# A change to a kernel

A Trainium2 kernel in raw Bass. Each change is traced through the code before it is run; then its result is given, and at the end why.

## The inputs

From the reference program:

~~~python
kernel_name = 'mk_decoder_preln_d1_seqx_r4_41ae4d'
~~~

The reference program's inputs, by name, type and shape:

~~~text
x: float32 [8, 512, 256]
ctx_1024: float32 [8, 64, 256]
mask_SxS2_ik1: int32 [512, 64]
L0_attn_w_q: float32 [16, 64, 256]
L0_attn_w_k: float32 [16, 64, 256]
L0_attn_w_v: float32 [16, 64, 256]
L0_attn_w_o: float32 [1024, 256]
L0_xattn_Wq: float32 [256, 256]
L0_xattn_bq: float32 [256]
L0_xattn_Wk: float32 [256, 256]
L0_xattn_bk: float32 [256]
L0_xattn_Wv: float32 [256, 256]
L0_xattn_bv: float32 [256]
L0_ffn_w1_w: float32 [1024, 256]
L0_ffn_w1_s: float32 [1024]
L0_ffn_w2_w: float32 [1024, 256]
L0_ffn_w2_s: float32 [1024]
L0_ffn_h1_w: float32 [1024, 1024]
L0_ffn_h1_s: float32 [1024]
L0_ffn_h2_w: float32 [1024, 1024]
L0_ffn_h2_s: float32 [1024]
L0_ffn_w3_w: float32 [256, 1024]
L0_ffn_w3_s: float32 [256]
~~~

## The kernel

This version passes the check below. Parts that the changes do not touch are left out, as marked.

~~~python
import concourse.bass as bass
from concourse import mybir
from contextlib import ExitStack
B, T, C, H = 8, 512, 256, 16
NT = 4
NEG = -1e30
EPS = 1e-5
NG, NP = B * H, B * H // 2
FIRST_BYTE = 16512
class Waits:
    def __init__(self, e):
        self.e, self.at = e, {}
    def wait_ge(self, sem, n):
        if n > self.at.get(sem.name, 0):
            self.at[sem.name] = n
            self.e.wait_ge(sem, n)
HEAD = {
    "PE": """
        idle.0 rows.0.0 rows.0.1 idle.1 v.0 k.0 q.0 k.1 v.1 v.2 S.0.3 S.0.2 S.0.1 q.1 v.3 S.1.3 S.1.2 k.2 T.0.2
        v.4 T.0.1 T.0.0 S.1.1 q.2 k.3 AV.0.0 AV.0.1 S.2.3 T.1.2 S.2.2 q.3 T.1.1 S.2.1 T.1.0 k.4 q.4 v.5 S.3.3
        S.3.2 AV.1.0 AV.1.1 T.2.0 T.2.2 v.6 v.7 T.2.1 S.3.1 AV.2.0 S.4.3 AV.2.1 O.1 T.3.2 S.4.2 T.3.0 S.4.1
        T.3.1 k.5 q.5 AV.3.0 AV.3.1 O.2 S.5.3 S.5.2 T.4.2 T.4.0 k.6 rows.1.0 T.4.1 S.5.1 AV.4.0 rows.1.1 q.6
# ... lines 23 to 53 left out
BATCH = {
# ... lines 55 to 100 left out
TAIL = {
# ... lines 102 to 112 left out
    "ACT": """
# ... lines 114 to 133 left out
        fh.12 silu.0.5 fh.13 fh.14 big.12 hh.0.5 silu.0.6 silu.0.7 fh.15 hh.0.6 hh.0.7 fh.16 big.13 big.14""",
    "DVE": """
        ql.54 ys.52.0 lsum.0.0 ys.52.1 vl.56 pl.53.2.0 os.51 r.53.0 m.54.3.0 pl.53.2.1 m.54.2.0 m.54.2.1
        m.54.3.1 kl.55 lnorm.0.0 pl.53.1.1 os.52 r.54.2 vl.57 pl.53.1.0 m.54.0.1 m.54.1.0 ql.55 m.54.0.0
# ... lines 138 to 174 left out
def steps(text):
    return [(k, *map(int, a)) for k, *a in (t.split(".") for t in text.split())]
def batch(engine, c):
    out = []
    for t in BATCH[engine].split():
        kind, lag, *a = t.split(":")
        if kind in ("ls", "lc", "rs", "ln0", "ln2", "tt2", "rows", "rows_high", "rows_low"):
            n, end = c + int(lag), B
        else:
            n, end = 8 * c + 6 + int(lag), NP + (kind in ("O", "os"))
        if n < end:
            out.append((kind, n, *map(int, a)))
    return out
BY_BLOCK = 2
SUM_AT = {2: "sumld", 3: "sums", 5: "sumst", 6: "sumlook"}
LAST_SUMS = {0: ("sums", 6), 1: ("sumst", 6), 2: ("sumlook", 6), 3: ("sumld", 7), 4: ("sums", 7), 5: ("sumst", 7), 6: ("sumlook", 7)}
def later():
    ln = ("lsum", "lpow", "lnorm")
    def xs(b):
        return [(f"xs{k}", b) for k in range(1, 5)] + [("xe", b), ("xr", b)]
    def xt(b, which):
        return [(k, b, which, j) for k in ("xt", "xth", "xtl")[b >= BY_BLOCK:] for j in range(2)]
    def norm(b, which):
        return [(k, b, which) for k in ln] + [("tv" if which else "tt", b)] * (b >= BY_BLOCK)
    def xpt(b):
        return [("xpt", b), ("xph", b), ("xpl", b)]
    def xo(b):
        return [(k, b, tt) for k in ("xo", "xoa") for tt in range(2)] + [("xst", b)] + norm(b, 1)
    def also(b, at):
        n = b + 1
        out = []
        if n < B:
# ... lines 207 to 211 left out
            if at == ("h", 0):
                out.append(("xload2", n))
            if at == ("h", first + 1):
                out += xs(n)
# ... lines 216 to 221 left out
        if at == ("h", 7) and b + 2 < B:
            out += norm(b + 2, 0) + [("td", b + 2)]
            if b + 3 < B:
                out.append(("xload", b + 3))
        return out
    o = [("s3",), ("xload", 2)]
    o.insert(0, ("xst", 0))
    look = 0
    for b in range(B):
        if b:
            for m in range(8):
# ... lines 233 to 235 left out
                if b == B - 1 and m in (3, 5):
                    o.append(("w3", m // 2 - 1))
                if b < 4 and m == 0:
                    o.append(("sumcp", b - 1))
                if (b, m) == (6, 5):
                    o.append(("sumld", 6))
                if b == B - 1 and m == 5:
                    o += [("src", 0, "11"), ("wld", 0)]
            o += [("hh", b, 7), ("hl", b, 7)] + also(b, ("w", 7))
        if b == B - 1:
            loads = [("src", 0, "21"), ("src", 0, "12"), ("wld", 1), ("src", 0, "22"), ("wld", 2), ("wld", 3), None, ("wld", 4)]
        for m in range(8):
            if (b, m) == (0, 0):
# ... lines 249 to 252 left out
                o += [("h", 0, 3), ("ft", 0), ("fm", 0), ("gelu", 0, 3), ("hst", 0, 3)] + also(0, ("h", 3))
            else:
                o += [(k, b, m) for k in ("h", "gelu", "hst")] + also(b, ("h", m))
            if b == 0 and m == 2:
                o.append(("flag", 0))
            if 0 < b < 6 and m < 2:
                o.append(("look", 2 * b - 2 + m))
            if (0 < b < 6 and m == 0) or (b < 5 and m == 2):
                o.append(("lookld", look))
                look += 1
            if b < 6 and m in SUM_AT:
                o.append((SUM_AT[m], b))
            if b == 6 and m in LAST_SUMS:
                o.append(LAST_SUMS[m])
            if b == B - 1:
                o += [("flag", 1)] * (m == 0) + [("ft", 1), ("fm", 1)] * (m == 2)
            if b == B - 1:
                o += [loads[m]] * (loads[m] is not None)
                if 1 < m < 6:
                    o += [(k, 0, 0, m - 2) for k in ("oh", "ol")]
                if m == 6:
                    o += [("tsum", 0, j, k) for j in range(3) for k in range(4)]
    o.append(("use", 1))
    o += [("wld", 5), ("wld", 6)]
    for p in range(B // 2):
        o += pair(p)
    return o
PRODUCTS = 7
def pair(p):
    o = []
    last = p == B // 2 - 1
    def after(i, m):
        if i == 0:
            return [("s1", p, m)]
        if i == 1:
            return [("c11", p, m)]
        return [(("u2", "u3", "c21", "c22", "c12")[i - 2], p, m)]
    def split(p, q, m):
        return [("ge", p, q, m)] * (q > 0) + [("Gh", p, q, m), ("Gl", p, q, m)]
    for i in range(PRODUCTS):
        new = (p, i + 1) if i < PRODUCTS - 1 else (p + 1, 0)
        for m in range(4):
            o.append(("prod", p, i, m))
            if new[0] < B // 2:
                o += [("oh", *new, m), ("ol", *new, m)]
            if m:
                o += after(i, m - 1)
            if i == 0 and p:
                o += split(p - 1, 3, m)
            if i in (2, 3) and m % 2:
                o += split(p, 0, 2 * (i - 2) + m // 2)
            if i in (5, 6):
                o += split(p, i - 4, m)
            if last and i == 6 and m > 1:
                o += split(p, 3, m - 2)
            if p and (i, m) in ((1, 1), (3, 2)):
                b = 2 * p - 2 + i // 2
                o += [("of", b), ("xg", b + 2)]
            if last and (i, m) == (6, 2):
                o.append(("of", 2 * p))
        o += after(i, 3)
        if p and i < 2:
            o.append(("go", p - 1, 2 + i))
        if i in (3, 5):
            o.append(("go", p, i // 4))
        if i == 0:
            o += [("tsum", p, 3, k) for k in range(4)]
        if (p, i) == (0, 2):
            o += [("xg", 0), ("xg", 1)]
        if 2 <= i <= 5 and not last:
            o.append(("src", p + 1, ("11", "12", "22", "21")[i - 2]))
        if i == 5 and not last:
            o += [("tsum", p + 1, j, k) for j in range(3) for k in range(4)]
    if last:
        o += split(p, 3, 2) + split(p, 3, 3) + [("go", p, 2), ("go", p, 3), ("of", 2 * p + 1)]
    return o
LOOP = range(6)
ORDER = {engine: steps(HEAD[engine]) + [i for c in LOOP for i in batch(engine, c)] + steps(TAIL[engine])
         for engine in BATCH}
for _engine in ORDER:
    ORDER[_engine] += later()
def counted(engine, *kinds):
    seq = [i for i in ORDER[engine] if i[0] in kinds]
    return {i[1:] if len(kinds) == 1 else i: n + 1 for n, i in enumerate(seq)}
def program(nc, A, out):
    RMAX = bass.bass_isa.ReduceOp.max
    f32, f32r, i32 = mybir.dt.float32, mybir.dt.float32r, mybir.dt.int32
    ACT, ALU, AX = mybir.ActivationFunctionType, mybir.AluOpType, mybir.AxisListType
    root = ExitStack()
    x1_d = nc.dram_tensor("x1_scratch", (B, T, C), f32, kind="Internal").ap()
    x2_d = nc.dram_tensor("x2_scratch", (B, T, C), f32, kind="Internal").ap()
    xt_d = nc.dram_tensor("xt_scratch", (B, 4, 128, 256), f32, kind="Internal").ap()
    xa_d = nc.dram_tensor("xa_scratch", (B, 4, 128, 256), f32, kind="Internal").ap()
    ws_d = nc.dram_tensor("ws_scratch", (7, 128, 2048), f32, kind="Internal").ap()
    h_d = nc.dram_tensor("h_scratch", (B, 8, 128, T), f32, kind="Internal").ap()
# ... lines 348 to 351 left out
    def sem(name):
        return root.enter_context(nc.semaphore(name))
    def at(kb, name, shape, dt=f32):
        return nc.alloc_sbuf_tensor_at(name, shape, dt, offset=FIRST_BYTE + round(1024 * kb))
    psum = [root.enter_context(nc.psum_tensor(f"bank{i}", [128, 512], f32)) for i in range(8)]
# ... lines 357 to 366 left out
    L = 1.65625
# ... lines 368 to 377 left out
    PT = at(L + 128, "PT", [128, 2, 2, 1280], f32r)
# ... lines 379 to 418 left out
    opb = [at(L + k, f"op{i}", [128, 4, 2, 512], f32r) for i, k in enumerate((0, 172))]
    srcb = [at(L + k, f"src{i}", [128, 4, 512]) for i, k in enumerate((64, 16, 24, 72, 80))]
    wset = [at(L + k, f"ws{i}", [128, 4, 4, 128], f32r) for i, k in enumerate((108, 198, 148, 156, 128, 136, 164))]
    sA = at(L + 188, "sA", [128, 4, 512])
    uB = at(L + 48, "uB", [128, 4, 512])
    G = [at(L + k, f"G{i}", [128, 2, 512], f32r) for i, k in enumerate((32, 36, 40, 44, 56, 60, 144, 122))]
# ... lines 425 to 447 left out
    OFF = {0: 0, 1: 512, 3: 896, 2: 1024}
    POFF = {3: 0, 2: 512, 1: 896, 0: 1152}
    S_COLS = {3: (0, 512), 2: (0, 384), 1: (0, 256), 0: (256, 384)}
    def part(w, i, c, a, b):
        return w[:, i, c, a:b] if c is not None else w[:, i, :, a:b]
    stage = [Pb[0][:, 0, 0:512], Pb[0][:, 0, 512:1024], Pb[0][:, 1, 0:1024], Pb[1][:, 0, 0:1024], Pb[1][:, 1, 0:768]]
    stage += [x[:, :, :].rearrange("p t c -> p (t c)") for x in xb[1:3]]
    apieces = []
    for name, W, scale, c, a, b, k in (
# ... lines 457 to 462 left out
        t = stage[k].rearrange("p (k f) -> p k f", k=2) if c is None else stage[k][:, 0:b - a]
        apieces.append((src, part(W, 0, c, a, b), part(W, 1, c, a, b), scale, t, k))
    for c in range(2):
        cs = slice(c * 1024, c * 1024 + 1024)
        apieces.append((A["wo"][:, cs], flat(Wo, 0)[:, cs], flat(Wo, 1)[:, cs], 1.0, stage[5 + c], 5 + c))
    again = {7: 3, 8: 5, 9: 6}
    K_W, Q_W, V_W, O_W = (1, 5), (2, 7), (3, 8), 10
    STAGED = {(0, 0): 2, (0, 1): 3, (1, 0): 8, (1, 1): 5}
    banks, earlier = {}, {}
    user, turn = [None] * 8, 0
    for item in ORDER["PE"]:
# ... lines 474 to 477 left out
        elif item[0] in ("S", "T"):
            use, turn = (turn % 8, (turn + 1) % 8), turn + 2
        elif item[0] in ("rows", "k", "q", "v", "AV", "O", "xk", "xf", "xc", "xv", "xs", "xsr", "xpt", "xt", "xo", "ft", "g", "u", "h"):
# ... lines 481 to 483 left out
        banks[item] = [psum[k] for k in use]
        earlier[item] = [user[k] for k in use if user[k] is not None]
        for j, k in enumerate(use):
            user[k] = (item, j)
# ... lines 488 to 497 left out
        if kind in ("k", "q"):
# ... lines 499 to 515 left out
        if kind in ("xs", "xsr"):
# ... lines 517 to 536 left out
    def claim(w, item):
        for before, j in earlier[item]:
            w.wait_ge(*read_done(before, j))
        return banks[item]
    def keep_warm(e, out, n):
        for _ in range(n):
            e.transpose(out[:, 0:128], ident[:, :], ident[:, :])
    def xT_done(b):
        return 2 * b + 2
    def at_S(P, i):
        return 3 * P + 4 - max(i, 1)
    T_at, hi_at, plo_at = counted("PE", "T"), counted("ACT", "ph"), counted("DVE", "pl")
    max_at, exp_at, norm_at = counted("DVE", "m"), counted("ACT", "e"), counted("POOL", "n")
    def P_tile(P, i, a):
        return Pb[P % 2][:, a, POFF[i]:POFF[i] + 128 * (i + 1)]
    def PT_part(k, u, h):
        if u < 2:
            return PT[:, u, k, 0:1024].rearrange("p (b r) -> p b r", r=128)[:, :, 64 * h:64 * h + 64]
        return PT[:, :, k, 1024:1280].rearrange("p a (b r) -> p a b r", r=128)[:, :, :, 64 * h:64 * h + 64]
    def T_part(P, u, h):
        if u < 2:
            return banks["T", P, u][h][:, :].rearrange("p (b r) -> p b r", r=64)
        return banks["T", P, u][h][:, 0:256].rearrange("p (a b r) -> p a b r", a=2, r=64)
    def rows_from(b, j):
        if b < BY_BLOCK:
            return bank["rows", b, j][:, :]
        return xn[:, :, :].rearrange("p t c -> p (t c)").rearrange("p (a k t i) -> p k a t i", a=4, k=2, t=NT)[:, j]
    def rows_to(b, k, j):
        x = XTb[b % 2][:, k, j, :]
        return x if b < BY_BLOCK else x.rearrange("p (t a i) -> p a t i", t=NT, a=4)
    def pe_attention(e, w):
        def mm3(dst, whi, wlo, xhi, xlo, first, last):
            e.matmul(dst, whi, xhi, start=first, stop=False)
            e.matmul(dst, whi, xlo, start=False, stop=False)
            return e.matmul(dst, wlo, xhi, start=False, stop=last)
        def idle_work(k):
            w.wait_ge(s_const, 2)
            for n in range((24, 0)[k]):
                e.transpose(psum[3][:, 0:128], ident[:, :], ident[:, :])
            for n in range((20, 30)[k]):
                for a in range(2):
                    e.transpose(psum[2 + a][:, 128:192], ident[own[a], :], ident[own[a], own[a]])
        def rows(b, j):
            out, = claim(w, ("rows", b, j))
            w.wait_ge(s_const, 2)
            w.wait_ge(s_xnorm, b + 1)
            for t in range(NT):
                m = e.transpose(out[:, t * 128:t * 128 + 128], xn[:, t, j * 128:j * 128 + 128], ident[:, :])
            m.then_inc(s_xnT, 1)
        def project(P, kind):
            b, fs = P // 8, slice(P % 8 * 128, P % 8 * 128 + 128)
            W, X = (Wk if kind == "k" else Wq), XTb[b % 2]
            out, = claim(w, (kind, P))
            w.wait_ge(s_alo, (K_W if kind == "k" else Q_W)[P > 1])
            w.wait_ge(s_xlo, xT_done(b))
            for c in range(2):
                m = mm3(out[:, :], W[:, 0, c, fs], W[:, 1, c, fs], X[:, 0, c, :], X[:, 1, c, :], c == 0, c == 1)
            m.then_inc(s_qk, 1)
        def values(n):
            Hf, t = divmod(n, 4)
            b, hh = divmod(Hf, 2)
            X = XTb[b % 2]
            out, = claim(w, ("v", n))
            ts, fs = slice(t * 128, t * 128 + 128), slice(hh * 512, hh * 512 + 512)
            w.wait_ge(s_alo, V_W[hh])
            w.wait_ge(s_xlo, xT_done(b))
            for c in range(2):
                m = mm3(out[:, :], X[:, 0, c, ts], X[:, 1, c, ts], Wv[:, 0, c, fs], Wv[:, 1, c, fs], c == 0, c == 1)
            m.then_inc(s_v, 1)
        def scores(P, i0):
            Q, K = Qb[P % 2], Kb[P % 2]
            out = claim(w, ("S", P, i0))
            w.wait_ge(s_qklo, 2 * P + 2)
            for i in ((1, 0) if i0 == 1 else (i0,)):
                qs, at = slice(i * 128, i * 128 + 128), slice(*S_COLS[i])
                for k, (x, y) in enumerate(((0, 0), (0, 1), (1, 0))):
                    for a in range(2):
                        m = e.matmul(out[a][:, at], Q[own[a], x, qs], K[own[a], y, 0:128 * (i + 1)], start=k == 0,
                                     stop=k == 2)
            m.then_inc(s_S, 1)
        def transposes(P, u):
            out, col = claim(w, ("T", P, u)), 0
            for a in ((u,) if u < 2 else (0, 1)):
                for j in ((0, 1, 3) if u < 2 else (2,)):
                    for i in range(j, 4):
                        w.wait_ge(s_norm, norm_at[P, i, a])
                        for h in range(2):
                            m = e.transpose(out[h][:, col:col + 64], P_tile(P, i, a)[own[h], j * 128:j * 128 + 128],
                                            ident[own[h], own[h]])
                        col += 64
            m.then_inc(s_T, 1)
        def weighted(P, a):
            V = Vb[P // 4 % 2]
# ... lines 630 to 641 left out
        def out_product(L):
            Qr, tt = divmod(L - 1, 2)
            out, = claim(w, ("O", L))
            w.wait_ge(s_alo, O_W)
            w.wait_ge(s_ylo, 2 * Qr + 2)
            for t in (2 * tt, 2 * tt + 1):
                o, ts = out[:, t % 2 * 256:t % 2 * 256 + 256], slice(t * 128, t * 128 + 128)
                for i in range(2):
                    P = 2 * Qr + i
                    Y = Yb[P % 4]
                    m = mm3(o, Y[:, 0, ts], Y[:, 1, ts], Wo[:, 0, P % 8, :], Wo[:, 1, P % 8, :], i == 0, i == 1)
            m.then_inc(s_o, 1)
# ... lines 654 to 656 left out
        def copy(dst, src, scale=1.0):
            return e.activation(dst, src, ACT.Copy, scale=scale)
        def piece(j):
            src, hi, lo, scale, tile, k = apieces[j]
            w.wait_ge(s_ald[k], 32 if j in again else 16)
            copy(hi, tile, scale).then_inc(s_ahi, 1)
        def rows_high(b, j):
            w.wait_ge(s_xnT, 2 * b + j + 1)
            copy(rows_to(b, 0, j), rows_from(b, j)).then_inc(s_xhi, 1)
        def kq_high(P, kind):
            w.wait_ge(s_qk, 2 * P + 1 + (kind == "q"))
            w.wait_ge(s_S, 3 * (P - 1))
            copy((Kb if kind == "k" else Qb)[P % 2][:, 0, :], bank[kind, P][:, :]).then_inc(s_qkhi, 1)
        def v_high(n):
            Hf, t = divmod(n, 4)
            w.wait_ge(s_v, n + 1)
            w.wait_ge(s_av, 8 * (Hf - 1))
            v4 = Vb[Hf % 2][:, t, :, :].rearrange("p q (s d) -> p q s d", d=64)
            src = bank["v", n][:, :].rearrange("p (q a d) -> p q a d", q=4, a=2)
            copy(v4[:, :, 0:4:3, :], src).then_inc(s_vhi, 1)
        def y_other(P, a):
            g = 2 * P + a
            w.wait_ge(s_av, g + 1)
            w.wait_ge(s_y, g - 1)
            copy(ytmp[own[a], :], bank["AV", P, a][own[1 - a], :]).then_inc(s_ytmp, 1)
        def exp(P, i, a):
            p, st_, k = P_tile(P, i, a), stats[P % 4], 2 * (3 - i) + a
            w.wait_ge(s_max, max_at[P, i, a])
            e.activation(p, p, ACT.Exp, bias=st_[:, k:k + 1], scale=-1.0,
                         accum_out=st_[:, 8 + k:9 + k]).then_inc(s_exp, 1)
        def pt_high(P, u, h):
            w.wait_ge(s_T, T_at[P, u])
            w.wait_ge(s_av, 2 * P + (u - 1 if u < 2 else 0))
            copy(PT_part(0, u, h), T_part(P, u, h)).then_inc(s_pthi, 1)
        return {"wh": piece, "rows_high": rows_high, "kh": lambda P: kq_high(P, "k"), "qh": lambda P: kq_high(P, "q"),
                "vh": v_high, "yo": y_other, "e": exp, "ph": pt_high}
    def dve_attention(e, w):
        def minus(dst, a, b):
            return e.tensor_tensor(dst, a, b.bitcast(f32), ALU.subtract)
        def piece(j):
            src, hi, lo, scale, tile, k = apieces[j]
            w.wait_ge(s_ahi, j + 1)
            if scale != 1.0:
                m = e.scalar_tensor_tensor(lo, tile, scale, hi.bitcast(f32), ALU.mult, ALU.subtract)
            else:
                m = minus(lo, tile, hi)
            m.then_inc(s_alo, 1)
        def first_sums():
            w.wait_ge(s_x0, 16)
            for t in range(2):
                e.bn_stats(small[:, t, 0:6], xb[0][:, t, :])
        def ln_sums(b):
            w.wait_ge(s_xnorm, b)
            w.wait_ge(s_xld[b % 3], 16 * (b // 3 + 1))
            for t in range(0 if b else 2, NT):
                m = e.bn_stats(small[:, t, 0:6], xb[b % 3][:, t, :])
            m.then_inc(s_ln, 1)
        def ln_scale(b):
            w.wait_ge(s_ln, 3 * b + 1)
            for t in range(NT):
                m = e.bn_aggr(small[:, t, 6:8], small[:, t, 0:6])
            m.then_inc(s_ln, 1)
            w.wait_ge(s_ln, 3 * b + 2)
            e.tensor_scalar(small[:, :, 8:9], small[:, :, 7:8], EPS, None, ALU.add).then_inc(s_ln, 1)
        def ln_norm(b, t0):
            w.wait_ge(s_rstd, b + 1)
            w.wait_ge(s_xnT, 2 * min(b, BY_BLOCK))
            w.wait_ge(s_xlo, 2 * b)
            for t in (t0, t0 + 1):
                m = e.tensor_scalar(xn[:, t, :], xb[b % 3][:, t, :], small[:, t, 6:7], small[:, t, 8:9],
                                    ALU.subtract, ALU.mult)
            if t0:
                m.then_inc(s_xnorm, 1)
        def rows_low(b, j):
            w.wait_ge(s_xhi, 2 * b + j + 1)
            minus(rows_to(b, 1, j), rows_from(b, j), rows_to(b, 0, j)).then_inc(s_xlo, 1)
        def blocks(b, q):
            w.wait_ge(s_xnorm, b + 1)
            w.wait_ge(s_x1st[b % 2], 16 * (b // 2))
            x = xn[:, :, :].rearrange("p t (k q j) -> p q k t j", k=2, q=4)[:, q]
            y = xb[(b + 1) % 3][:, q, :].rearrange("p (k t j) -> p k t j", k=2, t=NT)
            e.transpose(y, x).then_inc(s_xnt, 1)
        def kq_low(P, kind):
            T1 = (Kb if kind == "k" else Qb)[P % 2]
            w.wait_ge(s_qkhi, 2 * P + 1 + (kind == "q"))
            minus(T1[:, 1, :], bank[kind, P][:, :], T1[:, 0, :]).then_inc(s_qklo, 1)
        def v_low(n):
            Hf, t = divmod(n, 4)
            w.wait_ge(s_vhi, n + 1)
            v4 = Vb[Hf % 2][:, t, :, :].rearrange("p q (s d) -> p q s d", d=64)
            src = bank["v", n][:, :].rearrange("p (q a d) -> p q a d", q=4, a=2)
            minus(v4[:, :, 1:3, :], src, v4[:, :, 0:4:3, :]).then_inc(s_vlo, 1)
        def y_sum(P, a):
            w.wait_ge(s_ytmp, 2 * P + a + 1)
            w.wait_ge(s_ylo, P)
            e.tensor_tensor(Yf[own[a], :], bank["AV", P, a][own[a], :], ytmp[own[a], :], ALU.add).then_inc(s_y, 1)
        def out_sum(L):
            Qr, tt = divmod(L - 1, 2)
            b = Qr // 4
            xt = xb[b % 3][:, 2 * tt:2 * tt + 2, :].rearrange("p t c -> p (t c)")
            w.wait_ge(s_o, L)
            w.wait_ge(s_xnorm, b + 1)
            if Qr % 4:
                w.wait_ge(s_xacc, L - 2)
            e.tensor_tensor(xt, xt, bank["O", L][:, :], ALU.add).then_inc(s_xacc, 1)
        def row_max(P, i, a):
            n, k = 128 * (i + 1), 2 * (3 - i) + a
            w.wait_ge(s_S, at_S(P, i))
            if P >= 2:
                for u in (a, 2):
                    w.wait_ge(s_T, T_at[P - 2, u])
            else:
                w.wait_ge(s_const, 5)
                w.wait_ge(s_alo, STAGED[P, a])
            e.tensor_tensor_reduce(P_tile(P, i, a), banks["S", P, max(i, 1)][a][:, slice(*S_COLS[i])], cmask[:, 512 - n:512], -1.0, 3.0e38,
                                   ALU.add, ALU.min, stats[P % 4][:, k:k + 1]).then_inc(s_max, 1)
        def recip(P, i0):
            st_, k = stats[P % 4], 0 if i0 == 2 else 4
            for i in (i0, i0 + 1):
                for a in range(2):
                    w.wait_ge(s_exp, exp_at[P, i, a])
            e.reciprocal(st_[:, 16 + k:20 + k], st_[:, 8 + k:12 + k]).then_inc(s_recip, 1)
        def pt_low(P, u, h):
            w.wait_ge(s_pthi, hi_at[P, u, h])
            minus(PT_part(1, u, h), T_part(P, u, h), PT_part(0, u, h)).then_inc(s_ptlo, 1)
# ... lines 782 to 785 left out
    def pool_attention(e, w):
        def rstd(b):
            w.wait_ge(s_ln, 3 * b + 3)
            w.wait_ge(s_const, 3)
            e.tensor_tensor(small[:, :, 8:9], small[:, :, 8:9], half[:, :].rearrange("p (t o) -> p t o", o=1),
                            ALU.pow).then_inc(s_rstd, 1)
        def normalise(P, i, a):
            p, k = P_tile(P, i, a), 16 + 2 * (3 - i) + a
            w.wait_ge(s_recip, 2 * P + 1 + (i < 2))
            e.tensor_scalar(p, p, stats[P % 4][:, k:k + 1], 1.0, ALU.mult, ALU.mult).then_inc(s_norm, 1)
        def y_high(P):
            w.wait_ge(s_y, 2 * P + 2)
            if P >= 4:
                w.wait_ge(s_o, 2 * ((P - 4) // 2) + 2)
            e.tensor_scalar(Yb[P % 4][:, 0, :], Yf[:, :], 1.0, 1.0, ALU.mult, ALU.mult).then_inc(s_yhi, 1)
        def y_low(P):
            Y = Yb[P % 4]
            w.wait_ge(s_yhi, P + 1)
            e.tensor_tensor(Y[:, 1, :], Yf[:, :], Y[:, 0, :].bitcast(f32), ALU.subtract).then_inc(s_ylo, 1)
        def constants():
            e.memset(ident[:, :], 0.0).then_inc(s_const, 1)
            w.wait_ge(s_const, 1)
            e.affine_select(out=ident[:, :], in_=ident[:, :], compare_op=ALU.not_equal, fill=1.0, base=0,
                            pattern=[[-1, 128]], channel_multiplier=1).then_inc(s_const, 1)
            e.memset(half[:, :], -0.5).then_inc(s_const, 1)
        def mask():
            e.memset(cmask[:, :], 0.0).then_inc(s_const, 1)
            w.wait_ge(s_const, 4)
            e.affine_select(out=cmask[:, 384:512], in_=cmask[:, 384:512], compare_op=ALU.is_ge, fill=NEG, base=0,
                            pattern=[[-1, 128]], channel_multiplier=1).then_inc(s_const, 1)
        def rows_high(b, j):
            w.wait_ge(s_xnld, 64 * (b - BY_BLOCK + 1))
            w.wait_ge(s_qk, 16 * (b - 1))
            w.wait_ge(s_v, 8 * (b - 1))
            e.tensor_scalar(rows_to(b, 0, j), rows_from(b, j), 1.0, 1.0, ALU.mult, ALU.mult).then_inc(s_xhi, 1)
        def rows_low(b, j):
            w.wait_ge(s_xhi, 2 * b + j + 1)
            e.tensor_tensor(rows_to(b, 1, j), rows_from(b, j), rows_to(b, 0, j).bitcast(f32), ALU.subtract).then_inc(s_xlo, 1)
        return {"rows_high": rows_high, "rows_low": rows_low, "con": constants, "con2": mask, "rs": rstd, "n": normalise, "yh": y_high, "yl": y_low}
    def sp_attention(e, w):
        def piece(j):
            src, hi, lo, scale, tile, k = apieces[j]
            if j in again:
                w.wait_ge(s_alo, again[j] + 1)
            e.dma_start(tile, src).then_inc(s_ald[k], 16)
# ... lines 831 to 839 left out
        for b in range(B - 2):
            w.wait_ge(s_xacc, 8 * b + 8)
            e.dma_start(x1_v[b], xb[b % 3][:, :, :]).then_inc(s_x1st[b % 2], 16)
            n = b + 2 - BY_BLOCK
            w.wait_ge(s_xnt, 4 * (n + 1))
            e.dma_start(xa_d[b + 2].rearrange("q p f -> p q f"), xb[b % 3][:, :, :]).then_inc(s_xnst, 16)
# ... lines 846 to 851 left out
    LN = [i[1:] for i in ORDER["DVE"] if i[0] == "lsum"]
    XT = [i[1:3] for i in ORDER["DVE"] if i[0] == "xtl" and i[3] == 0]
# ... lines 854 to 858 left out
    s_x2T, s_x2hi, s_x2lo = sem("s_x2T"), sem("s_x2hi"), sem("s_x2lo")
    s_xtt, s_xtv, s_xts, s_xtd = sem("s_xtt"), sem("s_xtv"), sem("s_xts"), sem("s_xtd")
    s_xk, s_xkf, s_xkhi, s_xklo = sem("s_xk"), sem("s_xkf"), sem("s_xkhi"), sem("s_xklo")
    s_xf, s_xfhi, s_xflo = sem("s_xf"), sem("s_xfhi"), sem("s_xflo")
# ... lines 863 to 874 left out
    s_sand, s_wcp = sem("s_sand"), sem("s_wcp")
    s_src, s_T2 = [sem(f"s_src{k}") for k in range(5)], sem("s_T2")
    s_ws = [sem(f"s_ws{k}") for k in range(3)]
    s_ohi, s_olo, s_pr = sem("s_ohi"), sem("s_olo"), sem("s_pr")
    s_s1, s_add, s_ge = sem("s_s1"), sem("s_add"), sem("s_ge")
    s_Ghi, s_Glo, s_go = sem("s_Ghi"), sem("s_Glo"), sem("s_go")
    s_wl3, s_w3hi, s_w3lo = [sem("s_wl3_0"), sem("s_wl3_1")], sem("s_w3hi"), sem("s_w3lo")
    s_out, s_fs = sem("s_out"), sem("s_fs")
    s_xg = [sem(f"s_xg{k}") for k in range(2)]
# ... lines 884 to 890 left out
    for src, dst, cs, k in ((ct, ctr, 0, 0), (ct, ctr, 1, 1), (A["xwk"], XWk, 0, 0), (A["xwq"], XWq, 0, 1),
                            (A["xwv"], XWv, 0, 0)):
        c = slice(cs * 512, cs * 512 + 512)
        pieces.append((src[:, c], fl4(dst, 0)[:, c], fl4(dst, 1)[:, c], halves[k], k))
    for W, n, tiles in ((w1, "w1", "BA"), (w2, "w2", "BA")):
        for k in range(2):
            cs = slice(k * 1024, k * 1024 + 1024)
            pieces.append((A[n][:, cs], W[:, 0, k, :], W[:, 1, k, :], *wholes[tiles[k]]))
    for m in range(8):
        pieces.append((A["h1"][m], hw[m][:, 0, :], hw[m][:, 1, :], *wholes["FBACFBAC"[m]]))
    ld_at = [16 * len([q for q in pieces[:j + 1] if q[4] == p[4]]) for j, p in enumerate(pieces)]
    tile_after = {2: (0,), 3: (1,), 4: (2,), 7: (5,), 8: (6,), 10: (7,), 11: (8,), 13: (9,), 14: (10,), 15: (11,), 16: (12,)}
    rows7 = ((s_qk, 2 * NP), (s_v, NP))
    tile_free = {0: ((s_x2T, 2),), 1: ((s_x2T, 2),), 5: rows7, 6: rows7, 9: ((s_T, 3 * NP),), 12: ((s_x1st[1], 64),)}
    place_free = {0: ((s_av, 2 * (NP - 4)),), 2: ((s_v, NP),), 5: ((s_qk, 2 * NP),), 9: ((s_av, 2 * NP),), 13: ((s_o, NP),)}
    CTX, XKW, XQW, XVW, W1, W2 = (0, 1), (2,), (3,), (4,), (5, 6), (7, 8)
    T_P0 = max(n for (P, _), n in T_at.items() if P == NP - 2)
    def split_done(js):
        for j in js:
            yield s_lo2, j + 1
    def staged_done(js):
        for j in js:
            yield (s_big, j - 4) if j >= 5 else (s_lo2, j + 1)
    w3f = [kq[:, :, :, :, :].rearrange("p a b k n -> p (a b k n)"), vT[:, :, :, :].rearrange("p a b n -> p (a b n)")]
    w3 = [x.rearrange("p (c n) -> p c n", c=8) for x in w3f]
    xsf = xs[0][:, :, :].rearrange("p t c -> p (t c)")
    go_ = [go[:, 0:512], go[:, 512:1024]]
    stage3 = [stA[:, :], xsf]
    looks = [A["h2"][m] for m in range(8)] + [A["w3"][:, 0:1024], A["w3"][:, 1024:2048]]
    SET = (0, 1, 2, 4, 6, 5, 3)
    add_at, ge_at = counted("DVE", "u2", "u3", "c21", "c22", "c12"), counted("ACT", "c11", "ge")
    Gh_at, Gl_at = counted("ACT", "Gh"), counted("DVE", "Gl")
    def roles(p):
        r = {"11": 3, "12": 1, "22": 2, "21": 0, "T3": 4}
        for _ in range(p):
            r = {"11": r["11"], "12": r["T3"], "22": r["21"], "21": r["12"], "T3": r["22"]}
        return r
    def loads(p, role):
        at = roles(p)[role]
        n = sum(roles(q)[x] == at for q in range(p + 1) for x in ("11", "12", "22", "21"))
        return s_src[at], 16 * n
    def operand(p, i):
        r = roles(p)
        return srcb[r[("11", "21", "11", "T3", "21", "12", "22")[i]]]
    def made(p, i, k):
        if i in (0, 1, 6):
            return loads(p, ("11", "21")[i] if i < 2 else "22")
        return s_T2, 16 * p + 4 * {2: 2, 3: 0, 4: 3, 5: 1}[i] + k + 1
    def product_at(p, i, m):
        return 28 * p + 4 * i + m + 1
    def slot(p, q, m):
        return 4 * (q % 2) + m
    def slot_free(p, q):
        n = (4 * p + q - 2) // 2 + 1
        return (s_go, n) if q % 2 == 0 else (s_out, 2 * n)
    def ln_at(b, which):
        return 4 * LN.index((b, which))
    def moved(b):
        return s_xtd, 64 * (b - BY_BLOCK + 1)
    def xt_rows(b, which, j):
        if b < BY_BLOCK:
            return bank["xt", b, which, j][:, :]
        if which:
            return xtd[:, 512 * j:512 * j + 512]
        return xtd[:, :].rearrange("p (a k t i) -> p k a t i", a=4, k=2, t=NT)[:, j]
    def xt_parts(b, which, k, j):
        x = XTs[:, k, j, :]
        return x if b < BY_BLOCK or which else x.rearrange("p (t a i) -> p a t i", t=NT, a=4)
    def xt_at(b, which):
        return 2 * XT.index((b, which)) + 2
    POOL_HI = (0, 2, 4)
    FLAGS = (2, 3, 0, 1)
    LOOKED = {2: 4, 3: 8, 0: 12}
    def hhi_at(b, m):
        on = m in POOL_HI
        return s_hhi[0 if on else 1], (3 if on else 5) * b + len([i for i in range(m + 1) if (i in POOL_HI) == on])
    def pe_rest(e, w, steps):
        low = e.alloc_register("low_parts")
        def mm3(dst, whi, wlo, xhi, xlo, first, last):
            e.matmul(dst, whi, xhi, start=first, stop=False)
            e.matmul(dst, whi, xlo, start=False, stop=False)
            return e.matmul(dst, wlo, xhi, start=False, stop=last)
        def look_up(k):
            w.wait_ge(s_flag, FLAGS.index(k) + 1)
            e.reg_load(low, flags[0:1, 2 * k + 1:2 * k + 2].bitcast(i32))
        def scores_by_rows(b):
            out, = claim(w, ("xsr", b))
            w.wait_ge(s_xsc, b)
            for t in range(4):
                i = e.transpose(out[:, t * 128:t * 128 + 128], sT[:, t * 128:t * 128 + 128], ident[:, :])
            i.then_inc(s_xsT, 1)
        def hidden(out, src, m, ready, new=None, scores_of=0):
            for c in range(8):
# ... lines 984 to 988 left out
                if c < 7:
                    e.matmul(out[:, :], hw[m][:, 0, cs], src(1, c), start=False, stop=False)
            if new is not None:
                look_up(new)
            with e.If_ne(low, 0):
# ... lines 994 to 996 left out
        for item in ORDER["PE"]:
# ... lines 998 to 1119 left out
            elif kind == "prod":
# ... lines 1121 to 1125 left out
                lo = 4 * (7 * p + i) + 1
                w.wait_ge(s_olo, lo if m == 0 else lo + 3)
                with e.If_ne(low, 0):
                    for k in range(4):
                        if m == 0 and k:
                            e.wait_ge(s_olo, lo + k)
                        for part in range(2):
                            n = e.matmul(out[:, :], W[:, m, k, :].bitcast(f32), x[:, k, part, :].bitcast(f32),
                                         start=fresh and k == part == 0, stop=k == 3 and part == 1, skip_group_check=True)
                    n.then_inc(s_pr, 1)
                with e.Else():
                    for k in range(4):
                        if m == 0 and k:
                            e.wait_ge(s_olo, lo + k)
                        for part in range(2):
                            n = e.matmul(out[:, :], W[:, m, k, :], x[:, k, part, :], start=fresh and k == part == 0,
                                         stop=k == 3 and part == 1, skip_group_check=True)
                    n.then_inc(s_pr, 1)
            elif kind == "go":
# ... lines 1145 to 1147 left out
                out = psum[4:6] if q < 2 else psum[6:8]
                w.wait_ge(s_w3lo, 2)
                rows = [slice(t * 128, t * 128 + 128) for t in range(NT)]
                k0, first = 4 * (q in (1, 2)), q in (0, 2)
# ... lines 1152 to 1171 left out
    def act_rest(e, w, steps):
        def copy(dst, src):
            return e.activation(dst, src, ACT.Copy)
        for item in ORDER["ACT"]:
# ... lines 1176 to 1196 left out
            elif kind == "xth":
# ... lines 1198 to 1200 left out
                elif which:
                    w.wait_ge(s_xtv, b - BY_BLOCK + 1)
                else:
                    w.wait_ge(*moved(b))
# ... lines 1205 to 1334 left out
    def dve_rest(e, w, steps):
        def minus(dst, x, y):
            return e.tensor_tensor(dst, x, y.bitcast(f32), ALU.subtract)
        for item in ORDER["DVE"]:
# ... lines 1339 to 1345 left out
            elif kind == "mask":
                w.wait_ge(s_cld[0], 16)
                e.tensor_scalar(m01[:, :], mi, 0.0, None, ALU.not_equal).then_inc(s_m01, 1)
                w.wait_ge(s_m01, 1)
                e.tensor_scalar(mneg[:, :], m01[:, :], 1.0, 1e9, ALU.subtract, ALU.mult).then_inc(s_m01, 1)
            elif kind == "bqa":
                w.wait_ge(s_v, NP)
# ... lines 1353 to 1378 left out
            elif kind == "lnorm":
                b, which = a
                x = xs[0 if which or not b else 1]
                w.wait_ge(s_rstd2, LN.index((b, which)) + 1)
                w.wait_ge(s_x2T, min(2 * LN.index((b, which)), 4 * BY_BLOCK))
                if which and b >= BY_BLOCK:
                    w.wait_ge(s_xtt, 4 * (b - BY_BLOCK + 1))
                elif b > BY_BLOCK:
                    w.wait_ge(s_xtv, b - BY_BLOCK)
                if which:
                    for s in split_done(XVW):
# ... lines 1390 to 1406 left out
            elif kind == "tv":
# ... lines 1408 to 1410 left out
                for r in range(4):
                    for q in range(4):
# ... lines 1413 to 1415 left out
                        i = e.transpose(y, x)
                i.then_inc(s_xtv, 1)
            elif kind == "xka":
                m = a[0]
# ... lines 1420 to 1530 left out
            elif kind == "w3":
                cs = slice(a[0] * 1024, a[0] * 1024 + 1024)
                w.wait_ge(s_w3hi, a[0] + 1)
                minus(w3f[1][:, cs], stage3[a[0]], w3f[0][:, cs]).then_inc(s_w3lo, 1)
            elif kind == "sumlook":
                j = a[0]
# ... lines 1537 to 1542 left out
            elif kind == "ol":
                p, i, k = a
                g = 7 * p + i
                w.wait_ge(s_ohi, 4 * g + k + 1)
                minus(opb[g % 2][:, k, 1, :], operand(p, i)[:, k, :], opb[g % 2][:, k, 0, :]).then_inc(s_olo, 1)
            elif kind == "u2":
                p, m = a
# ... lines 1550 to 1568 left out
                e.tensor_tensor(Gf[slot(p, q, m)][:, :], psum[m][:, :], x[:, m, :],
                                ALU.add).then_inc(s_add, 1)
            elif kind == "Gl":
                p, q, m = a
                w.wait_ge(s_Ghi, Gh_at[p, q, m])
                minus(G[slot(p, q, m)][:, 1, :], Gf[slot(p, q, m)][:, :], G[slot(p, q, m)][:, 0, :]).then_inc(s_Glo, 1)
            elif kind == "of":
                b = a[0]
                s3 = s3b[:, :].rearrange("p (o n) -> p o n", o=1).broadcast_to([128, 2, 256])
                for j in range(2):
                    n = 2 * b + j
                    o = fout[j][:, :].rearrange("p (t n) -> p t n", t=2)
                    x = xg[b % 2][:, 2 * j:2 * j + 2, :]
                    w.wait_ge(s_out, n + 1)
                    w.wait_ge(s_cld[4], 16)
                    w.wait_ge(s_fs, 2 * n - 2)
                    e.tensor_tensor(o, psum[4 + 2 * (b % 2) + j][:, :].rearrange("p (t n) -> p t n", t=2), s3,
                                    ALU.mult).then_inc(s_fs, 1)
                    w.wait_ge(s_fs, 2 * n + 1)
                    w.wait_ge(s_xg[b % 2], 16 * (b // 2 + 1))
                    e.tensor_tensor(x, x, o, ALU.add).then_inc(s_fs, 1)
    def pool_rest(e, w, steps):
        for item in ORDER["POOL"]:
            kind, *a = item
            if kind in steps:
                steps[kind](*a)
            elif kind == "pz":
                w.wait_ge(s_T, T_P0)
                for i in range(2):
                    e.memset(pf[i][:, :, :], 0.0).then_inc(s_pz, 1)
            elif kind == "lpow":
                w.wait_ge(s_ln2, ln_at(*a) + 3)
                e.tensor_tensor(sm[:, :, 8:9], sm[:, :, 8:9], half[:, :].rearrange("p (t o) -> p t o", o=1),
                                ALU.pow).then_inc(s_rstd2, 1)
            elif kind == "hh" and a[1] in POOL_HI:
                b, m = a
                n = 8 * b + m
                w.wait_ge(s_h, n + 1)
                if b:
                    w.wait_ge(s_hid, 8 * b)
                else:
                    w.wait_ge(s_xv, 4)
                    w.wait_ge(s_xf, 2)
                    w.wait_ge(s_xc, 1)
                    if m == 7:
                        w.wait_ge(s_av, 2 * NP)
                e.tensor_scalar(Hb[m][:, 0, :], gt[n % 3][:, :], 1.0, 1.0, ALU.mult, ALU.mult).then_inc(s_hhi[0], 1)
            elif kind == "sums":
                j = a[0]
                x = [stC[:, 256 * q:256 * q + 256] for q in range(4)]
                w.wait_ge(s_sld, 32 * j + 32)
                e.tensor_tensor(x[3], x[2], x[3], ALU.add).then_inc(s_ssum, 1)
                e.tensor_tensor(x[2], x[0], x[2], ALU.subtract).then_inc(s_ssum, 1)
                w.wait_ge(s_ssum, 4 * j + 2)
                e.tensor_tensor(x[0], x[3], x[0], ALU.subtract).then_inc(s_ssum, 1)
                w.wait_ge(s_ssum, 4 * j + 3)
                e.tensor_tensor(x[1], x[1], x[0], ALU.subtract).then_inc(s_ssum, 1)
            elif kind == "tsum":
                p, j, k = a
                r = roles(p)
                out, x, y = ((("T3", "22", "12"), ("12", "12", "11"), ("11", "22", "12"), ("21", "21", "11")))[j]
                out, x, y = (srcb[r[n]][:, k, :] for n in (out, x, y))
                if j == 0:
                    w.wait_ge(*loads(p, "22"))
                    w.wait_ge(*loads(p, "12"))
                    if p:
                        w.wait_ge(s_olo, 28 * p)
                    else:
                        w.wait_ge(s_w3lo, 2)
                        w.wait_ge(s_xtv, B - BY_BLOCK)
                else:
                    if j == 1:
                        w.wait_ge(*loads(p, "11"))
                    else:
                        w.wait_ge(s_olo, 28 * p + 4 * (j - 2) + k + 1)
                    w.wait_ge(s_T2, 16 * p + 4 * (j - 1) + k + 1)
                e.tensor_tensor(out, x, y, ALU.subtract).then_inc(s_T2, 1)
    def sp_rest(e, w):
        for item in ORDER["SP"]:
            kind, *a = item
            if kind == "xload":
                b = a[0]
                if b >= 2:
                    w.wait_ge(s_ln2, ln_at(b - 1, 0) + 4)
                elif b:
                    w.wait_ge(s_T, 3 * NP)
                else:
                    w.wait_ge(s_x1st[1], 48)
                i = 0 if b == 0 else 1
                w.wait_ge(s_x1st[b % 2], 16 * (b // 2 + 1))
                e.dma_start(xs[i][:, :, :], x1_v[b]).then_inc(s_xs[i], 16)
            elif kind == "st":
                b = a[0]
                w.wait_ge(s_xacc, 8 * b + 8)
                e.dma_start(x1_v[b], xb[b % 3][:, :, :]).then_inc(s_x1st[b % 2], 16)
            elif kind == "ld":
                src, hi, lo, tile, k = pieces[a[0]]
                for s in tile_free.get(a[0], ()):
# ... lines 1667 to 1682 left out
            elif kind == "td":
                b = a[0]
                if b > BY_BLOCK:
                    w.wait_ge(s_x2lo, xt_at(b - 1, 1))
                else:
                    for s in staged_done((14,)):
                        w.wait_ge(*s)
                w.wait_ge(s_xtt, 4 * (b - BY_BLOCK + 1))
                e.dma_start(xt_d[b].rearrange("q p f -> p q f"), xtt[:, :, :]).then_inc(s_xts, 16)
                w.wait_ge(s_xts, 16 * (b - BY_BLOCK + 1))
                for q in range(4):
                    e.dma_start(xtd[32 * q:32 * q + 32, :].rearrange("p (a f) -> p a f", a=4),
# ... lines 1695 to 1753 left out
            elif kind == "src":
                p, r = a
                if p == 0:
                    if r != "11":
                        w.wait_ge(s_gu, 16 * B)
                    if r == "11":
                        w.wait_ge(s_w3lo, 2)
                else:
                    i = {"11": 2, "12": 3, "22": 4, "21": 5}[r]
                    w.wait_ge(s_olo, 28 * (p - 1) + 4 * i + 4)
                    w.wait_ge(s_T2, 16 * p)
                b, m0 = 2 * p + (r[1] == "2"), 4 * (r[0] == "2")
                w.wait_ge(s_hst[0], 64 * (b + 1))
                w.wait_ge(s_hst[1], 64 * (b + 1))
                sem_, _ = loads(p, r)
                e.dma_start(srcb[roles(p)[r]][:, :, :], h_d[b, m0:m0 + 4].rearrange("k p t -> p k t")).then_inc(sem_, 16)
            elif kind == "xg":
                b = a[0]
                if b == 0:
                    w.wait_ge(s_ln2, ln_at(B - 1, 0) + 4)
                elif b == 1:
                    w.wait_ge(s_xts, 16 * (B - BY_BLOCK))
                    w.wait_ge(s_xklo, 2)
                else:
# ... lines 1778 to 1794 left out
        def _(e):
            w = Waits(e)
            sp_attention(e, w)
            sp_rest(e, w)
        @block.gpsimd
        def _(e):
            w = Waits(e)
            pool_rest(e, w, pool_attention(e, w))
        @block.scalar
        def _(e):
            w = Waits(e)
            act_rest(e, w, act_attention(e, w))
        @block.vector
        def _(e):
            w = Waits(e)
            dve_rest(e, w, dve_attention(e, w))
        @block.tensor
        def _(e):
            w = Waits(e)
            pe_rest(e, w, pe_attention(e, w))
    root.close()
def kernel(**inputs):
# ... lines 1817 to 1820 left out
    I = {k: np.asarray(v) for k, v in inputs.items()}
    def kt(w):
        o, i = w.shape
        return w.T.reshape(i // 128, 128, o).transpose(1, 0, 2).reshape(128, -1)
    def mkt(w):
        o, i = w.shape
        return w.T.reshape(i // 128, 128, o // 128, 128).transpose(2, 1, 0, 3).reshape(o // 128, 128, i)
# ... lines 1828 to 1851 left out
    aps = {k: nc.dram_tensor(f"in_{k}", v.shape, _mybir.dt.from_np(v.dtype), kind="ExternalInput").ap()
           for k, v in a.items()}
    out = nc.dram_tensor("out_0", (B, T, C), _mybir.dt.float32, kind="ExternalOutput").ap()
# ... lines 1855 to 1858 left out
~~~

## The check

Each version is built for the chip and then run in the instruction-level simulator with its race detector on. The run must end, and the outputs must be finite and agree with the reference within bounds. A version can fail by a data race, a semaphore race, a deadlock, NaN or inf, wrong values, a read of memory that it has not written, or a refusal by the build. The simulator fills memory that was never written with NaN and refuses most reads of bytes that still belong to an earlier tile. The race detector takes semaphore waits and drains, with what follows from them, as order. Queue order serves between TensorE's matmuls and transposes, except in the row-tile case below; on another engine it does not order a compute instruction's write after an earlier compute instruction's read, whatever the distance. It also counts as data races, when nothing orders them, two engines on one PSUM bank and 32-partition quadrant, reads included; two matmuls from different row tiles of one tiling mode into one bank and quadrant; and two Pool instructions in which different Q7 cores both read or both write the same 16 partitions, the cores being counted from each operand's start partition. A wait on an engine's compute instruction covers its earlier compute instructions. Most reads of SBUF or PSUM bytes last written under another tensor's name are refused, padding included.

## Change 1, to the kernel above

~~~diff
--- before.py
+++ after.py
@@ -271,7 +271,7 @@
                 if 1 < m < 6:
                     o += [(k, 0, 0, m - 2) for k in ("oh", "ol")]
                 if m == 6:
-                    o += [("tsum", 0, j, k) for j in range(3) for k in range(4)]
+                    o += [("tsum", 0, j, k) for j in range(2) for k in range(4)]
     o.append(("use", 1))
     o += [("wld", 5), ("wld", 6)]
     for p in range(B // 2):
@@ -297,8 +297,15 @@
                 o += [("oh", *new, m), ("ol", *new, m)]
             if m:
                 o += after(i, m - 1)
-            if i == 0 and p:
-                o += split(p - 1, 3, m)
+            if i == 6 and not last:
+                o.append(("tsum", p + 1, 0, m))
+            if i == 0:
+                if p:
+                    o.append(("tsum", p, 1, m))
+                    o += split(p - 1, 3, m)
+                o.append(("tsum", p, 2, m))
+            if i == 2:
+                o.append(("tsum", p, 3, m))
             if i in (2, 3) and m % 2:
                 o += split(p, 0, 2 * (i - 2) + m // 2)
             if i in (5, 6):
@@ -315,14 +322,10 @@
             o.append(("go", p - 1, 2 + i))
         if i in (3, 5):
             o.append(("go", p, i // 4))
-        if i == 0:
-            o += [("tsum", p, 3, k) for k in range(4)]
         if (p, i) == (0, 2):
             o += [("xg", 0), ("xg", 1)]
         if 2 <= i <= 5 and not last:
             o.append(("src", p + 1, ("11", "12", "22", "21")[i - 2]))
-        if i == 5 and not last:
-            o += [("tsum", p + 1, j, k) for j in range(3) for k in range(4)]
     if last:
         o += split(p, 3, 2) + split(p, 3, 3) + [("go", p, 2), ("go", p, 3), ("of", 2 * p + 1)]
     return o
@@ -1587,6 +1590,26 @@
                     w.wait_ge(s_fs, 2 * n + 1)
                     w.wait_ge(s_xg[b % 2], 16 * (b // 2 + 1))
                     e.tensor_tensor(x, x, o, ALU.add).then_inc(s_fs, 1)
+            elif kind == "tsum":
+                p, j, k = a
+                r = roles(p)
+                out, x, y = ((("T3", "22", "12"), ("12", "12", "11"), ("11", "22", "12"), ("21", "21", "11")))[j]
+                out, x, y = (srcb[r[n]][:, k, :] for n in (out, x, y))
+                if j == 0:
+                    w.wait_ge(*loads(p, "22"))
+                    w.wait_ge(*loads(p, "12"))
+                    if p:
+                        w.wait_ge(s_olo, 28 * p)
+                    else:
+                        w.wait_ge(s_w3lo, 2)
+                        w.wait_ge(s_xtv, B - BY_BLOCK)
+                else:
+                    if j == 1:
+                        w.wait_ge(*loads(p, "11"))
+                    else:
+                        w.wait_ge(s_olo, 28 * p + 4 * (j - 2) + k + 1)
+                    w.wait_ge(s_T2, 16 * p + 4 * (j - 1) + k + 1)
+                e.tensor_tensor(out, x, y, ALU.subtract).then_inc(s_T2, 1)
     def pool_rest(e, w, steps):
         for item in ORDER["POOL"]:
             kind, *a = item
@@ -1623,26 +1646,6 @@
                 e.tensor_tensor(x[0], x[3], x[0], ALU.subtract).then_inc(s_ssum, 1)
                 w.wait_ge(s_ssum, 4 * j + 3)
                 e.tensor_tensor(x[1], x[1], x[0], ALU.subtract).then_inc(s_ssum, 1)
-            elif kind == "tsum":
-                p, j, k = a
-                r = roles(p)
-                out, x, y = ((("T3", "22", "12"), ("12", "12", "11"), ("11", "22", "12"), ("21", "21", "11")))[j]
-                out, x, y = (srcb[r[n]][:, k, :] for n in (out, x, y))
-                if j == 0:
-                    w.wait_ge(*loads(p, "22"))
-                    w.wait_ge(*loads(p, "12"))
-                    if p:
-                        w.wait_ge(s_olo, 28 * p)
-                    else:
-                        w.wait_ge(s_w3lo, 2)
-                        w.wait_ge(s_xtv, B - BY_BLOCK)
-                else:
-                    if j == 1:
-                        w.wait_ge(*loads(p, "11"))
-                    else:
-                        w.wait_ge(s_olo, 28 * p + 4 * (j - 2) + k + 1)
-                    w.wait_ge(s_T2, 16 * p + 4 * (j - 1) + k + 1)
-                e.tensor_tensor(out, x, y, ALU.subtract).then_inc(s_T2, 1)
     def sp_rest(e, w):
         for item in ORDER["SP"]:
             kind, *a = item
~~~

### Trace

1. The diff, in order.
 - `later`: at b = 7, m = 6 only `tsum` j = 0, 1 of pair 0 remain, where j = 0, 1, 2 stood.
 - `pair`, loop body: j = 0 of pair p+1 goes one m at a time into i == 6. Inside i == 0, j = 1 (for p > 0) goes before `split(p - 1, 3, m)` and j = 2 after it. j = 3 goes into i == 2.
 - `pair`, after the loop: the two block lists of `tsum` are gone.
 - `dve_rest` gains the `tsum` branch and `pool_rest` loses it. It touches `srcb`, `s_T2`, `s_olo`, the `s_src` semaphores, `s_w3lo` and `s_xtv`.

2. Operand legality. Each `tsum` is `e.tensor_tensor(out, x, y, ALU.subtract)` on float32 `[128, 512]` slices of `srcb`, all in SBUF at partition 0. VectorE takes such operands, and both inputs start in the same quadrant. No allocation changes, so space is unaffected.

3. Is every `tsum` still issued exactly once? For pair 0, j = 0, 1 come from `later`, j = 2 from i = 0 and j = 3 from i = 2. For p > 0, j = 0 comes from pair p-1 at i = 6, j = 1 and 2 from i = 0, and j = 3 from i = 2. That is 16 per pair, so `s_T2` reaches 16(p+1) as before. All increments come from one engine, DVE.

4. Does pair 0 hang DVE at b = 7, m = 6? j = 0 waits for the loads "22" and "12", which SP has at m = 3 and m = 1, for `s_w3lo` 2, whose `w3` steps are earlier on DVE at m = 3 and 5, and for `s_xtv` 6, from earlier `tv` steps. j = 1 waits for load "11", issued earlier. The lines behind `s_gu` and `wld` are left out and are not guessed at; nothing printed closes a cycle.

5. Do the later pairs hang? `src(p+1, "11")` follows i = 2 on SP and waits `s_T2` 16(p+1). The last of these is `tsum(p,3,3)` at i = 2, m = 3, which waits for `ol(p,1,3)`, issued in i = 0. `tsum(p+1,0,m)` at i = 6 waits `s_olo` 28(p+1), met by `ol(p,6,3)` from i = 5, and for the loads "12" and "22". These need `ol(p,3,3)` and `ol(p,4,3)`, both earlier on DVE. No cycle is found.

6. The waits inside the branch use `16 * p + 4 * (j - 1) + k + 1`. This number names `tsum(p, j-1, k)` only if all four k of one j are issued before the next j. Pair 0 at i = 0: j = 0 and 1 have given 8 increments, and `tsum(0,1,k)` is increment 4+k+1. `tsum(0,2,k)` waits exactly 4+k+1. Pair 0 is covered.

7. Pair 1, i = 0, by hand. The base is 16, and j = 0 in pair 0's i = 6 brings 20. The DVE order is then:
 - m = 0: `tsum(1,1,0)` gives 21, then `Gl(0,3,0)`, then `tsum(1,2,0)` waits 16+4+0+1 = 21 and gives 22. That wait is exact.
 - m = 1: `tsum(1,1,1)` gives 23, then `Gl(0,3,1)`, then `tsum(1,2,1)` waits 22 and gives 24.
 - m = 2: `tsum(1,1,2)` gives 25, and `tsum(1,2,2)` waits 23.
 - m = 3: `tsum(1,1,3)` gives 27, and `tsum(1,2,3)` waits 24.
 From m = 1 on, the wait is already satisfied before the neighbouring j = 1 instruction has completed.

8. Do those two instructions share bytes? The table gives j = 1 as `("12", "12", "11")` and j = 2 as `("11", "22", "12")`. `tsum(1,1,1)` writes "12"[1] and reads "11"[1]. `tsum(1,2,1)` reads "12"[1] and writes "11"[1]. So there is a read after a write on "12"[1] and a write after a read on "11"[1], with roles(1) mapping "12" to srcb[4] and "11" to srcb[3].

9. Does anything else order the pair? The other wait of `tsum(1,2,1)` is `s_olo` 28+0+2 = 30, for `ol(1,0,1)`, issued back in pair 0's i = 6. The `Gl(0,3,1)` between them waits on `s_Ghi`, an ACT instruction. Its inputs come from pair 0's last product and add, which precede `tsum(1,1,1)`. ACT's `oh(1,1,1)` takes a load ("21") and waits on no `s_T2` value of this pair. `s_Glo` from that `Gl` is not awaited by DVE before the second `tsum`. The engine body of `s1` is in left-out lines. No printed wait orders the two.

10. Is VectorE queue order enough? The Trainium skill (VectorE: DVE Perf Modes) states that the DRAIN does not make a same-engine read after write safe. It also reports that one intervening DVE op removes the stale read on silicon, and `Gl` does stand between. That does not help the write of "11"[1] after the read: the check states that queue order outside TensorE does not order a write after an earlier read at any distance.

11. Consumers of the reordered counts. `oh(p,2,k)` wants j = 2 at offset 9+k; `tsum(p,2,k)` now has offset 6+2k, that is 6, 8, 10, 12, against 9, 10, 11, 12, so it is covered. `tsum(p,3,k)` waits on the same offsets and is covered too. `oh(p,5,k)` wants j = 1 at 5+k, which is now too low, but ACT has passed offset 12 for i = 2 by then, so it is covered. `tsum(p,1,k)` waits 16p+k+1, exact for j = 0.

12. Weighing. No cycle appears in printed lines, and nothing is illegal. The certain fault is the missing order between `tsum(p,1,m)` and `tsum(p,2,m)` for p ≥ 1, m ≥ 1, caused by interleaving j = 1 and j = 2 under counts that assume blocks. It is absent in pair 0 and would first be met at `tsum(1,2,1)`. Values may well come out right in order, so the forecast is that the race detector reports a data race on `srcb`.

Verdict before the run: it fails with a data race (chance of passing: 4 in 100).

### Result

The version failed with a data race.

~~~text
RaceCondition: Single-core race (core 0)
READ(src4_149) without proper synchronization with prior op WRITE(src4_149) which is DVE instruction #2810, but this READ is only synchronized with DVE instructions through #2808.
Prior Instruction I-9709 : DVE TensorTensor out=[dt.float32@src4_149_set+512:[[2048, 128], [1, 512]]] in=[dt.float32@src4_149_set+512:[[2048, 128], [1, 512]], dt.float32@src3_148_set+512:[[2048, 128], [1, 512]]] op=AluOpType.subtract  update:S[s_T2]++1
Current Instruction I-9714 : DVE TensorTensor wait:S[s_T2]>=22 out=[dt.float32@src3_148_set+512:[[2048, 128], [1, 512]]] in=[dt.float32@src0_145_set+512:[[2048, 128], [1, 512]], dt.float32@src4_149_set+512:[[2048, 128], [1, 512]]] op=AluOpType.subtract  update:S[s_T2]++1
~~~

## Trying a fix

Steps 7 to 9 found this: I-9709 is `tsum(1,1,1)`, increment 23, and I-9714 is `tsum(1,2,1)`, whose `S[s_T2]>=22` stops one short on `src4`. The new i == 0 order needs a j = 2 wait of 16p+5+2k for p > 0; correcting the count keeps the interleaving.

~~~diff
--- before.py
+++ after.py
@@ -1609,5 +1609,5 @@
                     else:
                         w.wait_ge(s_olo, 28 * p + 4 * (j - 2) + k + 1)
-                    w.wait_ge(s_T2, 16 * p + 4 * (j - 1) + k + 1)
+                    w.wait_ge(s_T2, 16 * p + (2 * k + 5 if p and j == 2 else 4 * (j - 1) + k + 1))
                 e.tensor_tensor(out, x, y, ALU.subtract).then_inc(s_T2, 1)
     def pool_rest(e, w, steps):
~~~

For p > 0 the j = 2 waits become offsets 5, 7, 9, 11, each the increment of `tsum(p,1,k)` issued just before, so the read of "12" and the overwrite of "11" are both ordered without a cycle. Pair 0 keeps its block counts. Offsets 9 to 12 still cover j = 2 for `oh(p,2,k)` and j = 3, and `oh(p,5,k)` follows offset 12. A hidden race in left-out lines of later pairs remains the risk, a small one. Chance of passing: 88 in 100.

The patched version passed the check.

The run confirms that the corrected count orders these steps and that no second fault appears in the check; the patched version was not run on a chip. The patch cures the fault and keeps the interleaving. `made` still returns offset 5+k for i = 5, where `tsum(p,1,k)` for p > 0 now stands at 5+2k; from k = 1 on that count is too low, and it serves because offset 12 has been waited for earlier. That `oh(p,5,k)` follows offset 12 rests on left-out ACT lines.

## Why change 1 failed

The rule is the check's: VectorE queue order does not replace a wait. The original kernel ran `tsum` on Pool in blocks of four, so the same formula named the exact producer; pair 0 still keeps that order.

The Trainium skill (VectorE: DVE Perf Modes) says DRAIN does not secure a same-engine read after write, yet one intervening DVE op removed the measured stale reads. `Gl(0,3,1)` stands between, so harm on a chip is unclear; not run.

The trace in hindsight. The forecast was right. Steps 7, 8 and 9 decided it, and they hold. Step 9 rested partly on the left-out ACT bodies of `ge` and `Gh`; the result settles that doubt, since nothing else ordered this pair. Step 11 assumed that `oh` runs on ACT, whose lines are left out. The patched version leaves the placement untouched, which supports the no-cycle findings of steps 4 and 5.

To carry over. When a change interleaves steps that were issued in blocks, recount every semaphore wait computed by a closed formula over those blocks, for each order in which the steps are now issued, and compare it with the producer's actual place in the new order.
